# A change to a kernel

A Trainium2 kernel in Tile for eight cores. Each change is traced through the code before it is run; then its result is given, and at the end why.

## The inputs

From the reference program:

~~~python
kernel_name = 'mk_early_fusion_d1_tok_img512_r4_da2184'
~~~

The reference program's inputs, by name, type and shape, before any split over the cores:

~~~text
x: bfloat16 [16, 3, 224, 224]
txt: bfloat16 [16, 128, 128]
L0_tok_W: bfloat16 [128, 2352]
L0_tok_b: bfloat16 [128]
L0_tok_class_token: bfloat16 [1, 128]
L0_tok_pos_embed: bfloat16 [65, 128]
L0_attn_Wqk: bfloat16 [128, 256]
L0_attn_bqk: bfloat16 [256]
L0_attn_lepe_w: bfloat16 [128, 1, 3]
L0_attn_lepe_b: bfloat16 [128]
L0_ffn_gate_w: bfloat16 [8, 128]
L0_ffn_biases: bfloat16 [8]
L0_ffn_w1: bfloat16 [8, 128, 256]
L0_ffn_w3: bfloat16 [8, 128, 256]
L0_ffn_w2: bfloat16 [8, 256, 128]
L0_ffn_sw1: bfloat16 [128, 256]
L0_ffn_sw3: bfloat16 [128, 256]
L0_ffn_sw2: bfloat16 [256, 128]
~~~

## The kernel

This version passes the check below.

~~~python
import ml_dtypes
import numpy as np
from concourse import bass, mybir
from concourse.libnrt import PhysicalAddress, get_dma_mask_from_physical, physical_to_logical_core_id
BF = mybir.dt.bfloat16
F32 = mybir.dt.float32
ACT = mybir.ActivationFunctionType
ALU = mybir.AluOpType
ENG = mybir.EngineType
D = (0, 1, 0, 0, 2)
CH = ((0, 226), (226, 386))
TOK = (6, 7)
ORDER = (
    "G.8.1.0 G.5.0.1 G.0.1.2 G.6.1.3 TH..0. S.5.0. U.8.1.4 G.1.0.5 S.0.1. G.7.0.1 S.1.0. U.8.0.2 S.8.1. "
    "G.2.1.5 S.6.1. CT..0.0 H.8.1. S.7.0. L.0.0.3 CC..0. L.1.0.4 C.8.0. T.8.1. X.0.0. G.0.0.1 S.2.1. G.1.1.0 "
    "G.8.0.2 X.1.0. S.0.0. U.0.0.5 U.0.1.3 S.8.0. G.2.0.1 H.0.0. U.1.0.4 S.1.1. P.8.0. U.1.1.2 H.0.1. S.2.0. "
    "G.4.0.0 G.7.1.5 H.1.0. C.1.1. T.0.0. G.6.0.1 S.7.1. P.1.1. X.2.0. G.4.1.3 S.4.0. T.8.0. G.3.0.2 S.6.0. "
    "X.3.0. U.2.0.4 T.1.1. S.3.0. U.3.0.5 X.4.0. G.3.1.0 C.2.0. T.0.1. U.4.0.1 X.5.0. C.3.0. U.4.1.2 P.2.0. "
    "U.2.1.4 H.4.0. T.1.0. S.3.1. U.5.0.5 C.2.1. X.6.0. U.5.1.0 T.4.0. X.7.0. S.4.1. P.3.0. U.6.0.1 H.5.0. "
    "U.3.1.4 U.7.0.3 C.3.1. H.6.0. T.2.0. T.5.0. P.2.1. T.3.0. H.7.0. U.7.1.5 T.6.0. P.3.1. H.4.1. C.7.1. "
    "G.5.1.4 T.7.0. S.5.1. T.2.1. T.4.1. EA..0. P.7.1. U.6.1.1 T.3.1. H.5.1. TA..0.3 H.6.1. YA..0. T.5.1. "
    "T.7.1. EB..0. T.6.1. TB..0. YB..0."
)
N = 193
NP = 194
NT = 2 * N
def input_shard_spec():
    ax = ("core_a", "core_b", "hbm")
    return {"x": (ax, None, None, None), "txt": (ax, None, None)}
def _chip(arm):
    first = int(arm) % 128 // 8 * 8
    return range(first, first + 8)
def _root_of(arm):
    rank = arm.logical % 8
    zero = arm.logical - rank
    return rank, next(p for p in _chip(arm) if physical_to_logical_core_id(p, arm.node_id_4) == zero)
def _tables():
    inv = 1.0 / 10000.0 ** (np.arange(8) / 8.0)
    ang = np.outer(np.arange(N), inv)
    cos, sin = np.cos(ang), np.sin(ang)
    cp = np.arange(128)
    s, h, j = cp // 64, (cp // 8) % 8, cp % 8
    sgn = np.where(s == 0, -1.0, 1.0)[:, None]
    cosT, sinT = cos[:, j].T, sin[:, j].T * sgn
    mask = (h[:, None] == (cp // 16)[None, :]).astype(np.float64)
    jj = np.arange(64) % 8
    ctab = np.zeros((128, 6, 64))
    for z, rows in enumerate((slice(65, 193), slice(0, 65))):
        n = len(cos[rows])
        ctab[:n, 3 * z] = cos[rows][:, jj]
        ctab[:n, 3 * z + 1] = -sin[rows][:, jj]
        ctab[:n, 3 * z + 2] = sin[rows][:, jj]
    f = lambda cols: np.concatenate(cols, 1).astype(ml_dtypes.bfloat16)
    return f([ctab.reshape(128, 384)]), f([mask, cosT, sinT])
def kernel(tc, ins, outs):
    nc = tc.nc
    out = outs[0]
    groups = [list(range(8))]
    t1, t2 = _tables()
    t1_d = nc.inline_tensor(t1, name="t1")
    t2_d = nc.inline_tensor(t2, name="t2")
    with (
        tc.tile_pool(name="sb", bufs=1) as sp,
        tc.tile_pool(name="wk", bufs=3) as wp,
        tc.tile_pool(name="ps", bufs=6, space=bass.MemoryType.PSUM) as pp,
        tc.tile_pool(name="po", bufs=1, space=bass.MemoryType.PSUM) as po,
        tc.manual_schedule(engines={ENG.PE, ENG.Activation, ENG.DVE, ENG.Pool, ENG.SP}),
    ):
        def bank(shape, dt=F32, nm="bk"):
            return pp.tile(list(shape), dt, name=nm, tag="bk")
        def sb(shape, dt, nm):
            return sp.tile(list(shape), dt, name=nm)
        nc.scalar.preload_act_table_set("natural_log_exp_and_others")
        txt = sb([128, 256], BF, "txt")
        nc.sync.dma_start(out=txt[:], in_=ins["txt"].rearrange("b (p t) c -> (b p) (t c)", t=2))
        W = sb([128, 2352], BF, "W")
        nc.scalar.dma_start(out=W[:], in_=ins["L0_tok_W"][:, :])
        X = sb([84, 4160], BF, "X")
        Wqk = sb([128, 256], BF, "Wqk")
        def load_x(eng, b, c):
            eng.dma_start(
                out=X[c * 28:(c + 1) * 28, b * 2048:(b + 1) * 2048].rearrange("p (h w) -> p h w", w=256),
                in_=bass.AP(ins["x"], (b * 3 + c) * 50176 - 32 * b, [[224, 28], [6272, 8], [1, 256]]),
            )
        load_x(nc.sync, 0, 0)
        load_x(nc.scalar, 0, 1)
        load_x(nc.sync, 0, 2)
        nc.scalar.dma_start(out=Wqk[:], in_=ins["L0_attn_Wqk"][:, :])
        load_x(nc.sync, 1, 0)
        load_x(nc.sync, 1, 1)
        load_x(nc.sync, 1, 2)
        T1 = sb([128, 384], BF, "T1")
        nc.sync.dma_start(out=T1[:], in_=t1_d[:, :])
        T2 = sb([128, 514], BF, "T2")
        nc.sync.dma_start(out=T2[:], in_=t2_d[:, :])
        w1 = sb([128, 9, 256], BF, "w1")
        w3 = sb([128, 9, 256], BF, "w3")
        w2 = sb([128, 9, 2, 128], BF, "w2")
        nc.sync.dma_start(out=w1[:, 8], in_=ins["L0_ffn_sw1"][:, :])
        nc.sync.dma_start(out=w3[:, 8], in_=ins["L0_ffn_sw3"][:, :])
        nc.sync.dma_start(out=w2[:, 8], in_=ins["L0_ffn_sw2"].rearrange("(p t) d -> p t d", t=2))
        nc.sync.dma_start(out=w1[:, 0:8], in_=ins["L0_ffn_w1"][:].rearrange("e d h -> d e h"))
        nc.sync.dma_start(out=w3[:, 0:8], in_=ins["L0_ffn_w3"][:].rearrange("e d h -> d e h"))
        nc.sync.dma_start(out=w2[:, 0:8], in_=ins["L0_ffn_w2"][:].rearrange("e (p t) d -> p e t d", t=2))
        idf = sb([128, 128], F32, "idf")
        nc.gpsimd.memset(idf[:], 0.0)
        nc.gpsimd.affine_select(
            out=idf[:], in_=idf[:], pattern=[[-1, 128]], compare_op=ALU.not_equal, fill=1.0, base=0, channel_multiplier=1
        )
        onesm = sb([128, 128], BF, "onesm")
        nc.vector.memset(onesm[:], 1.0 / 128.0)
        zer = sb([128, 512], BF, "zer")
        nc.vector.memset(zer[:].bitcast(F32), 0.0)
        bqk = sb([2, 256], BF, "bqk")
        nc.vector.memset(bqk[:], 1.0)
        idb = sb([128, 128], BF, "idb")
        nc.vector.tensor_copy(idb[:], idf[:])
        cen = sb([128, 128], BF, "cen")
        nc.vector.tensor_tensor(cen[:], idb[:], onesm[:], ALU.subtract)
        swp = sb([128, 128], BF, "swp")
        nc.vector.tensor_copy(swp[:, 0:64], idb[:, 64:128])
        nc.vector.tensor_copy(swp[:, 64:128], idb[:, 0:64])
        ones = sb([128, 512], BF, "ones")
        nc.vector.memset(ones[:], 1.0)
        epsL = sb([128, 1], F32, "epsL")
        nc.vector.memset(epsL[:], 1e-5)
        epsD = sb([128, 1], F32, "epsD")
        nc.vector.memset(epsD[:], N * 1e-6)
        onef = sb([1, 1], F32, "onef")
        nc.vector.memset(onef[:], 1.0)
        neg1 = sb([128, 1], F32, "neg1")
        nc.vector.memset(neg1[:], -1.0)
        nc.gpsimd.dma_start(out=bqk[0:1], in_=ins["L0_attn_bqk"][:].unsqueeze(0))
        rows = sb([75, 128], BF, "rows")
        lbr = sb([1, 128], BF, "lbr")
        nc.gpsimd.dma_start(out=lbr[:], in_=ins["L0_attn_lepe_b"][:].unsqueeze(0))
        nc.gpsimd.dma_start(out=rows[65:66], in_=ins["L0_tok_b"][:].unsqueeze(0))
        nc.gpsimd.dma_start(out=rows[66:67], in_=ins["L0_tok_class_token"][:, :])
        nc.gpsimd.dma_start(out=rows[0:65], in_=ins["L0_tok_pos_embed"][:, :])
        nc.gpsimd.dma_start(out=rows[67:75], in_=ins["L0_ffn_gate_w"][:, :])
        lw = sb([128, 3], BF, "lw")
        nc.gpsimd.dma_start(out=lw[:], in_=ins["L0_attn_lepe_w"].rearrange("c o k -> c (o k)"))
        gb = sb([97, 8], BF, "gb")
        nc.gpsimd.dma_start(out=gb[:], in_=ins["L0_ffn_biases"][:].unsqueeze(0).broadcast_to([97, 8]))
        lwf = sb([128, 3], F32, "lwf")
        dg = sb([128, 3, 128], BF, "dg")
        mask, cosT, sinT = T2[:, 0:128], T2[:, 128:128 + N], T2[:, 321:321 + N]
        ctab = T1[:].rearrange("p (k f) -> p k f", k=6)
        A = lambda dt, nm: sb([128, 2, NP], dt, nm)
        hT, hTb, hc, sq, lnv, rstd = A(F32, "hT"), A(BF, "hTb"), A(F32, "hc"), A(BF, "sq"), A(F32, "lnv"), A(F32, "rstd")
        xlo, xn, xnb, qe, q, qc, qs = A(BF, "xlo"), A(F32, "xn"), A(BF, "xnb"), A(F32, "qe"), A(BF, "q"), A(BF, "qc"), A(BF, "qs")
        h2b, hc2, sq2 = A(BF, "h2b"), A(F32, "hc2"), A(BF, "sq2")
        ln2, rs2 = A(F32, "ln2"), A(F32, "rs2")
        lnd, rec, md0, att = sb([97, 4, 8], F32, "lnd"), sb([97, 4, 8], F32, "rec"), sb([128, 2, 8], BF, "md0"), sb([97, 2, 2, 128], BF, "att")
        for a in (q, qc, qs):
            nc.gpsimd.memset(a[:, :, N:NP], 1.0)
        x2, h2 = sb([128, 2, N], BF, "x2f"), sb([128, 2, N], F32, "h2f")
        recv = [sb([128, 8, 256], BF, f"recv{b}") for b in range(2)]
        yos = [po.tile([128, 512], F32, name=f"yo{b}") for b in range(2)]
        yof = yos[0][:]
        yts = [yos[i][:, 0:hi - lo] for i, (lo, hi) in enumerate(CH)]
        rows_ = [(hi - lo) // 2 for lo, hi in CH]
        yo1 = yos[0][:rows_[1], 0:256].rearrange("p (i d) -> p i d", i=2)
        kvp = yos[1][:, 0:256].rearrange("p (b d) -> p b d", b=2)
        Wq = sb([128, 128], BF, "Wq")
        bq = sb([2, 128], BF, "bq")
        Wk = Wqk[:, 128:256].rearrange("p (h s j) -> p s h j", s=2, j=8)
        bk = bqk[:, 128:256].rearrange("p (h s j) -> p s h j", s=2, j=8)
        def dummy(k, n=512):
            for _ in range(k):
                nc.tensor.matmul(yof[:, :n], lhsT=onesm[:], rhs=zer[:, :n], start=True, stop=True)
        def ln_a(lo, hi):
            n = hi - lo
            sl = slice(lo, hi)
            cm = bank([128, 2, 2, n], nm="cm")
            nc.tensor.matmul(cm[:, 0], lhsT=cen[:], rhs=hTb[:, :, sl], start=True, stop=True)
            nc.tensor.matmul(cm[:, 1], lhsT=onesm[:], rhs=hTb[:, :, sl], start=True, stop=True)
            nc.scalar.activation(sq[:, :, sl], cm[:, 0], ACT.Square)
            return cm[:, 1]
        def ln_b(lo, hi):
            sl = slice(lo, hi)
            vp = bank([128, 2, hi - lo], nm="vp")
            nc.tensor.matmul(vp[:], lhsT=onesm[:], rhs=sq[:, :, sl], start=True, stop=True)
            nc.scalar.activation(lnv[:, :, sl], vp[:], ACT.Ln, bias=epsL[:])
        def ln_c(lo, hi):
            sl = slice(lo, hi)
            nc.scalar.activation(rstd[:, :, sl], lnv[:, :, sl], ACT.Exp, scale=-0.5)
        def centre(lo, hi, src, mp):
            sl = slice(lo, hi)
            nc.vector.tensor_tensor(hc[:, :, sl], src[:, :, sl], mp, ALU.subtract)
        def biases(n):
            kp = bank([128, 2, 128], nm="kp")
            qp = bank([128, 2, n], nm="qp")
            for b in range(2):
                nc.tensor.matmul(kp[:n, b], lhsT=ones[0:2, :n], rhs=bk, start=b == 0, stop=False, skip_group_check=True)
            nc.tensor.matmul(qp[:], lhsT=bq[:], rhs=ones[0:2, 0:2 * n].rearrange("p (b n) -> p b n", b=2), start=True, stop=False, skip_group_check=True)
            return kp, qp
        def norm(lo, hi):
            sl = slice(lo, hi)
            nc.vector.tensor_tensor(xnb[:, :, sl], hc[:, :, sl], rstd[:, :, sl], ALU.mult)
            nc.gpsimd.tensor_tensor(xn[:, :, sl], hc[:, :, sl], rstd[:, :, sl], ALU.mult)
            nc.gpsimd.tensor_tensor(xlo[:, :, sl], xn[:, :, sl], xnb[:, :, sl], ALU.subtract)
        def attn_a(lo, hi, kp, qp):
            n = hi - lo
            sl = slice(lo, hi)
            for b in range(2):
                nc.tensor.matmul(kp[:n, b], lhsT=xnb[:, b, sl], rhs=Wk, start=False, stop=True, skip_group_check=True)
            nc.tensor.matmul(qp[:], lhsT=Wq[:], rhs=xnb[:, :, sl], start=False, stop=True, skip_group_check=True)
            vps = bank([128, 2, 128], BF, nm="vps")
            for b in range(2):
                nc.tensor.transpose(vps[:n, b], xnb[:, b, sl], idb[:])
            return vps
        def attn_b(lo, hi, kp, qp, vps, mid=lambda: None, late=lambda f: f()):
            n = hi - lo
            sl = slice(lo, hi)
            first = lo > 0
            ke = wp.tile([128, 2, 128], F32, name="ke")
            k = wp.tile([128, 2, 128], BF, name="k")
            v = wp.tile([128, 2, 128], BF, name="v")
            kc = wp.tile([128, 2, 128], BF, name="kc")
            ks = wp.tile([128, 2, 128], BF, name="ks")
            ti = 0 if first else 3
            nc.scalar.activation(ke[:n], kp[:n], ACT.Exp, bias=neg1[:n])
            mid()
            nc.scalar.activation(qe[:, :, sl], qp[:], ACT.Exp, bias=neg1[:])
            late(lambda: nc.scalar.copy(v[:n], vps[:n]))
            nc.vector.scalar_tensor_tensor(k[:n], ke[:n], 1.0, kp[:n], ALU.min, ALU.max)
            nc.gpsimd.tensor_tensor(
                ks[:n, :, 64:128], k[:n, :, 0:64], ctab[:n, ti + 2].unsqueeze(1).broadcast_to([n, 2, 64]), ALU.mult)
            return k, kc, ks, v
        def attn_b2(lo, hi, qp, k, kc, ks, v):
            n = hi - lo
            sl = slice(lo, hi)
            ti = 0 if lo > 0 else 3
            nc.vector.tensor_tensor(
                kc[:n].rearrange("p b (s f) -> p (b s) f", s=2), k[:n].rearrange("p b (s f) -> p (b s) f", s=2),
                ctab[:n, ti].unsqueeze(1).broadcast_to([n, 4, 64]), ALU.mult)
            nc.vector.tensor_tensor(
                ks[:n, :, 0:64], k[:n, :, 64:128], ctab[:n, ti + 1].unsqueeze(1).broadcast_to([n, 2, 64]), ALU.mult)
            if lo == 0:
                nc.vector.scalar_tensor_tensor(q[:, :, sl], qe[:, :, sl], 1.0, qp[:], ALU.min, ALU.max)
        def text_q(qp):
            nc.vector.scalar_tensor_tensor(q[:, :, 65:N], qe[:, :, 65:N], 1.0, qp[:], ALU.min, ALU.max)
        def attn_c(lo, hi, k, kc, ks, v):
            n = hi - lo
            sl = slice(lo, hi)
            first = lo > 0
            st = dict(skip_group_check=True)
            for b in range(2):
                nc.tensor.matmul(ksp[:, b:b + 1], lhsT=k[:n, b], rhs=ones[:n, 0:1], start=first and b == 0, stop=not first, **st)
            for b in range(2):
                nc.tensor.matmul(kvp[:, b], lhsT=kc[:n, b], rhs=v[:n, b], start=first and b == 0, stop=False, **st)
            for b in range(2):
                nc.tensor.matmul(kvp[:, b], lhsT=ks[:n, b], rhs=v[:n, b], start=False, stop=not first, **st)
        def rope_w(lo, hi):
            n = hi - lo
            sl = slice(lo, hi)
            qw = bank([128, 2, n], nm="qw")
            nc.tensor.matmul(qw[:], lhsT=swp[:], rhs=q[:, :, sl], start=True, stop=True)
            cT = cosT[:, sl].unsqueeze(1).broadcast_to([128, 2, n])
            sT = sinT[:, sl].unsqueeze(1).broadcast_to([128, 2, n])
            nc.gpsimd.tensor_tensor(qc[:, :, sl], q[:, :, sl], cT, ALU.mult)
            return qw, sT
        def rope_q(lo, hi, qw, sT):
            nc.vector.tensor_tensor(qs[:, :, lo:hi], qw[:], sT, ALU.mult)
        def tap(k, lo, hi):
            for part in (xnb, xlo):
                for b in B2:
                    nc.tensor.matmul(acc[b][:, lo:hi], lhsT=dg[:, k], rhs=part[:, b, lo + k - 1:hi + k - 1], start=False, stop=True, skip_group_check=True)
        Wf = W[:].bitcast(F32).rearrange("p (c j) -> p c j", j=14)
        Xv = X[:].rearrange("p (b r) -> p b r", b=2)[:, :, 0:2048].rearrange("p b (h w) -> p b h w", w=256)
        wts = []
        def w_turn(g):
            m = min(4, 14 - 4 * g)
            wps = bank([84, 4, 128], nm="wps")
            for t in range(m):
                nc.tensor.transpose(wps[:, t], Wf[:, :, 4 * g + t], idf[:])
            wt = sb([84, 4, 128], F32, f"wt{g}")
            wts.append((m, wt, wps))
        def w_evac(g, eng):
            m, wt, wps = wts[g]
            if eng == "v":
                nc.vector.tensor_copy(wt[:, :m], wps[:, :m])
            else:
                nc.scalar.copy(wt[:, :m], wps[:, :m])
        B2 = range(2)
        md = sb([128, 2, 128], BF, "md")
        maskb = mask.unsqueeze(1).broadcast_to([128, 2, 128])
        dummy(4)
        tp = bank([128, 2, 128], BF)
        for t in range(2):
            nc.tensor.transpose(tp[:, t], txt[:, 128 * t:128 * t + 128], idb[:])
        dummy(1)
        nc.vector.tensor_copy(hTb[:, :, 65:N].rearrange("c b (p t) -> c b p t", t=2), tp[:].rearrange("c t (b p) -> c b p t", b=2))
        perm = lambda o, i: nc.vector.tensor_copy(
            o.rearrange("p (s h j) -> p s h j", s=2, j=8), i.rearrange("p (h s j) -> p s h j", s=2, j=8))
        mp = ln_a(65, N)
        centre(65, N, hTb, mp)
        dummy(1)
        ln_b(65, N)
        perm(Wq[:], Wqk[:, 0:128])
        perm(bq[:], bqk[:, 0:128])
        for g in range(4):
            w_turn(g)
        w_evac(0, "s")
        ln_c(65, N)
        rp = bank([128, 75], BF, nm="rp")
        rT = sb([128, 75], F32, "rT")
        posT, bT, clsT, gT = rT[:, 0:65], rT[:, 65:66], rT[:, 66:67], rT[:, 67:75]
        pe = bank([128, 2, 8, 8], nm="pe")
        def patches(b, lo, hi):
            for j in range(lo, hi):
                wtb = wts[j // 8][1][:].bitcast(BF).rearrange("p a (h t) -> p a h t", t=2)
                rhs = Xv[:, b, :, j:j + 197:28]
                nc.tensor.matmul(pe[:, b], lhsT=wtb[:, j % 8 // 2, :, j % 2], rhs=rhs, start=j == 0 and b == 0, stop=j == 27, skip_group_check=True)
        w_evac(1, "v")
        w_evac(2, "s")
        patches(0, 0, 8)
        nc.tensor.transpose(rp[:], rows[:], idb[:75, :75])
        nc.scalar.copy(rT[:], rp[:])
        norm(65, N)
        w_evac(3, "v")
        nc.vector.tensor_copy(lwf[:], lw[:])
        for b in range(2):
            nc.gpsimd.tensor_tensor(hTb[:, b, 0:1], clsT, posT[:, 0:1], ALU.mult)
            nc.gpsimd.tensor_tensor(hT[:, b, 0:1], clsT, posT[:, 0:1], ALU.mult)
        for k in range(3):
            nc.vector.tensor_scalar(dg[:, k], idb[:], lwf[:, k:k + 1], None, ALU.mult)
        patches(1, 0, 8)
        for lo, hi in ((8, 16), (16, 28)):
            for b in range(2):
                patches(b, lo, hi)
        kp, qp = biases(128)
        vps = attn_a(65, N, kp, qp)
        pos = posT[:, 1:65].unsqueeze(1).broadcast_to([128, 2, 64])
        pev = pe[:].rearrange("p b h w -> p b (h w)")
        nc.vector.scalar_tensor_tensor(hTb[:, :, 1:65], pev, bT, pos, ALU.add, ALU.mult)
        nc.vector.scalar_tensor_tensor(hT[:, :, 1:65], pev, bT, pos, ALU.add, ALU.mult)
        hlo = sb([128, 2, 65], BF, "hlo")
        nc.gpsimd.tensor_tensor(hlo[:], hT[:, :, 0:65], hTb[:, :, 0:65], ALU.subtract)
        def turn():
            mp = ln_a(0, 65)
            centre(0, 65, hT, mp)
        after = []
        kk = attn_b(65, N, kp, qp, vps, turn, after.append)
        acc = [bank([128, N], nm=f"acc{b}") for b in B2]
        for b in B2:
            nc.tensor.matmul(acc[b][:, 65:N], lhsT=idb[:], rhs=hTb[:, b, 65:N], start=True, stop=True, skip_group_check=True)
        tap(0, 66, N)
        ln_b(0, 65)
        ln_c(0, 65)
        after[0]()
        tap(1, 65, N)
        qp_text = qp
        kp, qp = biases(65)
        ksp = bank([128, 2], nm="ksp")
        attn_b2(65, N, qp_text, *kk)
        norm(0, 65)
        text_q(qp_text)
        vps = attn_a(0, 65, kp, qp)
        attn_c(65, N, *kk)
        qwt, sTt = rope_w(65, N)
        tap(2, 65, N - 1)
        for b in B2:
            for part in (hTb[:, b, 0:65], hlo[:, b]):
                nc.tensor.matmul(acc[b][:, 0:65], lhsT=idb[:], rhs=part, start=False, stop=True, skip_group_check=True)
        for b in B2:
            nc.tensor.matmul(acc[b][:], lhsT=lbr[:], rhs=ones[0:1, 0:N], start=False, stop=True, skip_group_check=True)
        tap(1, 0, 65)
        tap(0, 1, 66)
        tap(2, 0, 65)
        kk = attn_b(0, 65, kp, qp, vps)
        attn_b2(0, 65, qp, *kk)
        attn_c(0, 65, *kk)
        qw, sT = rope_w(0, 65)
        dp = bank([97, 4, 8], nm="dp")
        nc.vector.tensor_tensor(md0[:], mask[:, ::16].unsqueeze(1).broadcast_to([128, 2, 8]), ksp[:].unsqueeze(2).broadcast_to([128, 2, 8]), ALU.mult)
        half = lambda u: slice(97 * u, 97 * u + 97)
        for i in range(4):
            nc.tensor.matmul(dp[:, i], lhsT=q[:, i // 2, half(i % 2)], rhs=md0[:, i // 2], start=i == 0, stop=True, skip_group_check=True)
        nc.scalar.activation(lnd[:], dp[:], ACT.Ln, bias=epsD[:97])
        nc.scalar.activation(rec[:], lnd[:], ACT.Exp, scale=-1.0)
        rope_q(65, N, qwt, sTt)
        nc.vector.tensor_tensor(md[:], kvp, maskb, ALU.mult)
        rope_q(0, 65, qw, sT)
        nm = [bank([97, 2, 128], nm=f"nm{b}") for b in B2]
        for u in (1, 0):
            for b in B2:
                nc.tensor.matmul(nm[b][:, u], lhsT=qc[:, b, half(u)], rhs=md[:, b], start=u == 1, stop=False, skip_group_check=True)
                nc.tensor.matmul(nm[b][:, u], lhsT=qs[:, b, half(u)], rhs=md[:, b], start=False, stop=True, skip_group_check=True)
        dummy(2)
        nc.gpsimd.memset(h2b[:, :, N:NP], 0.0)
        xf = A(F32, "xf")
        nc.gpsimd.memset(xf[:, :, N:NP], 0.0)
        for b in B2:
            nc.gpsimd.memset(recv[b][:].bitcast(F32), 0.0)
        cm2, vp2 = [], []
        for b in B2:
            nc.vector.tensor_tensor(
                att[:, b].rearrange("p u (h e) -> p (u h) e", h=8), nm[b][:].rearrange("p u (h e) -> p (u h) e", h=8),
                rec[:, 2 * b:2 * b + 2].rearrange("p u h -> p (u h)").unsqueeze(2).broadcast_to([97, 16, 16]), ALU.mult)
        for b in B2:
            for u in B2:
                m = 97 - u
                nc.tensor.matmul(acc[b][:, 97 * u:97 * u + m], lhsT=att[:m, b, u], rhs=idb[:m, :m], start=False, stop=True, skip_group_check=True)
            nc.scalar.copy(h2b[:, b, 0:N], acc[b][:])
            cm2.append(bank([128, 256], nm=f"cm2{b}"))
            nc.tensor.matmul(cm2[b][:, :NP], lhsT=cen[:], rhs=h2b[:, b], start=True, stop=True)
            nc.scalar.activation(sq2[:, b], cm2[b][:, :NP], ACT.Square)
        mean2 = bank([128, 2, 256], nm="mean2")
        nc.tensor.matmul(mean2[:, :, :NP], lhsT=onesm[:], rhs=h2b[:], start=True, stop=True)
        vp2 = [bank([128, 256], nm=f"vp2{b}") for b in B2]
        for b in B2:
            nc.vector.tensor_copy(h2[:, b], acc[b][:])
        for b in B2:
            nc.tensor.matmul(vp2[b][:, :NP], lhsT=onesm[:], rhs=sq2[:, b], start=True, stop=True)
            nc.vector.tensor_tensor(hc2[:, b, 0:N], h2[:, b], mean2[:, b, :N], ALU.subtract)
        for b in B2:
            nc.scalar.activation(ln2[:, b], vp2[b][:, :NP], ACT.Ln, bias=epsL[:])
        for b in B2:
            nc.scalar.activation(rs2[:, b], ln2[:, b], ACT.Exp, scale=-0.5)
        dummy(D[4])
        for b in B2:
            nc.vector.tensor_tensor(xf[:, b, 0:N], hc2[:, b, 0:N], rs2[:, b, 0:N], ALU.mult)
        nc.gpsimd.tensor_tensor(x2[:, 0], hc2[:, 0, 0:N], rs2[:, 0, 0:N], ALU.mult)
        nc.vector.tensor_tensor(x2[:, 1], hc2[:, 1, 0:N], rs2[:, 1, 0:N], ALU.mult)
        nc.scalar.preload_act_table_set("silu_and_others")
        sm = lambda shape, nm: sb(shape, F32, nm)
        y = sb([128, 2, 256], BF, "y")
        x2f = x2[:].rearrange("p b n -> p (b n)")
        h2f = h2[:].rearrange("p b n -> p (b n)")
        sb_, mx, mb = (sm([97, 4, 8], nm) for nm in ("sb_", "mx", "mb"))
        g1, g2, th, u_ = sm([97, 4, 8], "g1"), sm([97, 4, 8], "g2"), sm([97, 4, 2], "th"), sm([97, 4, 2], "u_")
        du, su, ru = (sm([97, 4], nm) for nm in ("du", "su", "ru"))
        comb = sb([97, 4, 8], BF, "comb")
        scls = [bank([97, 2, 8], nm="scl") for _ in B2]
        def logits(b, u):
            nc.tensor.matmul(scls[b][:, u], lhsT=xf[:, b, 97 * u:97 * u + 97], rhs=gT, start=u == 0, stop=True, skip_group_check=True)
        def ranks(b):
            for u in B2:
                nc.vector.max(mx[:, 2 * b + u], scls[b][:, u])
            nc.vector.tensor_tensor(sb_[:, 2 * b:2 * b + 2], scls[b][:], gb[:].unsqueeze(1).broadcast_to([97, 2, 8]), ALU.add)
            for u in B2:
                nc.vector.max(mb[:, 2 * b + u], sb_[:, 2 * b + u])
        def weigh():
            b8 = lambda a: a.broadcast_to([97, 4, 8])
            nc.gpsimd.tensor_tensor(du[:], th[:, :, 0], th[:, :, 1], ALU.subtract)
            nc.vector.tensor_tensor(g1[:], sb_[:], b8(mb[:, :, 0:1]), ALU.is_ge)
            nc.gpsimd.tensor_tensor(g1[:], g1[:], b8(du[:].unsqueeze(2)), ALU.mult)
            nc.vector.tensor_scalar(u_[:], th[:], 1.0, 1e-30, ALU.add, ALU.max)
            nc.vector.tensor_tensor(g2[:], sb_[:], b8(mb[:, :, 1:2]), ALU.is_ge)
            nc.vector.tensor_tensor(su[:], u_[:, :, 0], u_[:, :, 1], ALU.add)
            nc.vector.tensor_tensor(g2[:], g2[:], b8(u_[:, :, 1:2]), ALU.mult)
            nc.vector.reciprocal(ru[:], su[:])
            nc.vector.tensor_tensor(g1[:], g1[:], g2[:], ALU.add)
            nc.vector.tensor_tensor(comb[:], g1[:], b8(ru[:].unsqueeze(2)), ALU.mult)
        xes = sb([128, 8, NT], BF, "xes")
        cT_ = sb([8, NT], BF, "cT_")
        cbc = sb([128, 8, NT], BF, "cbc")
        ysb = [sb([128, hi - lo], BF, f"ysb{c}") for c, (lo, hi) in enumerate(CH)]
        banks = [bank([128, 512], nm="mb") for _ in range(6)]
        at, sl, hid, done, toks = {}, {}, {}, [0, 0], 0
        im = lambda a: a.rearrange("p (b u) n -> p b (u n)", b=2)[:, :, 0:N]
        pair = lambda ap, c: ap[:, 0:2 * (CH[c][1] - CH[c][0])].rearrange("p (t n) -> p t n", t=2)
        four = lambda ap: ap[:, 0:388].rearrange("p (i n) -> p i n", i=4)
        def moe(op, e, c, k):
            nonlocal toks
            lo, hi = CH[c]
            if k is not None:
                at[op, e, c] = banks[k]
            if op in "GU":
                w, rhs = (w1, x2f[:, lo:hi]) if op == "G" else (w3, x2f[:, lo:hi] if e == 8 else xes[:, e, lo:hi])
                for t in range(2):
                    nc.tensor.matmul(pair(at[op, e, c], c)[:, t], lhsT=w[:, e, t::2], rhs=rhs, start=t == 0, stop=t == 1, skip_group_check=True)
            elif op == "S":
                sl[e, c] = sb([128, 2, hi - lo], BF, f"sl{e}_{c}")
                nc.scalar.activation(sl[e, c][:], pair(at["G", e, c], c), ACT.Silu)
            elif op == "H":
                hid[e, c] = wp.tile([128, 2, 256], BF, name="hid", bufs=8)[:, :, :hi - lo]
                nc.vector.tensor_tensor(hid[e, c], pair(at["U", e, c], c), sl[e, c][:], ALU.mult)
            elif op == "C":
                hid[e, c] = wp.tile([128, 2, 256], BF, name="bs", bufs=8)[:, :, :hi - lo]
                nc.scalar.copy(hid[e, c], pair(at["U", e, c], c))
            elif op == "P":
                nc.gpsimd.tensor_tensor(hid[e, c], hid[e, c], sl[e, c][:], ALU.mult)
            elif op == "T":
                tok = c == 1 and e in TOK
                if not tok:
                    done[c] += 1
                for t in range(2):
                    if not tok:
                        nc.tensor.matmul(yts[c], lhsT=w2[:, e, t], rhs=hid[e, c][:, t], start=done[c] == 1 and t == 0, stop=t == 1, skip_group_check=True)
                        continue
                    for i in range(2):
                        nc.tensor.matmul(yo1[:, i], lhsT=hid[e, c][:, t, i::2], rhs=w2[:, e, t], start=toks == 0, stop=t == 1, skip_group_check=True)
                        toks += 1
            elif op == "L":
                for i in range(4):
                    nc.tensor.matmul(four(at[op, e, c])[:, i], lhsT=comb[:, i, e:e + 1].broadcast_to([97, 128]), rhs=idb[:97, :97], start=i == 0, stop=True, skip_group_check=True)
            elif op == "X" and e < 2:
                nc.vector.tensor_tensor(xes[:, e].rearrange("p (b n) -> p b n", b=2), x2[:], im(four(at["L", e, c])), ALU.mult)
            elif op == "X":
                nc.vector.tensor_tensor(xes[:, e], x2f, cbc[:, e], ALU.mult)
            elif op == "TH":
                nc.scalar.activation(th[:], mx[:, :, 0:2], ACT.Tanh, scale=0.5)
                weigh()
            elif op == "CT":
                for i in range(4):
                    nc.tensor.matmul(four(at[op, e, c])[:8, i], lhsT=comb[:, i], rhs=idb[:97, :97], start=i == 0, stop=True, skip_group_check=True)
            elif op == "CC":
                nc.vector.tensor_copy(cT_[:].rearrange("p (b n) -> p b n", b=2), im(four(at["CT", e, c])[:8]))
                for x in range(2, 8):
                    nc.sync.dma_start(out=cbc[:, x], in_=cT_[x:x + 1].unsqueeze(1).broadcast_to([1, 128, NT]))
            elif op in ("EA", "EB"):
                c = "AB".index(op[1])
                nc.vector.tensor_tensor(ysb[c][:], yts[c], h2f[:, slice(*CH[c])], ALU.add)
            elif op == "TA":
                for i in range(2):
                    nc.tensor.matmul(at[op, e, c][:rows_[0], 128 * i:128 * i + 128], lhsT=ysb[0][:, i::2], rhs=idb[:], start=i == 0, stop=True, skip_group_check=True)
            elif op == "YA":
                nc.scalar.copy(y[:rows_[0], 0], at["TA", e, c][:rows_[0], 0:256])
                send(0)
            elif op == "TB":
                for i in range(2):
                    nc.tensor.matmul(yo1[:, i], lhsT=ysb[1][:, i::2], rhs=idb[:], start=toks == 0, stop=True, skip_group_check=True)
                    toks += 1
            elif op == "YB":
                nc.vector.tensor_copy(y[:rows_[1], 1, 0:128], yo1[:, 0])
                nc.scalar.copy(y[:rows_[1], 1, 128:256], yo1[:, 1])
                send(1)
            else:
                assert False, op
        with tc.collective(replica_groups=groups, shared_outs=[recv[0][:], recv[1][:]], sems=2) as cc:
            def send(b):
                for arm in tc.SwitchCoreId([ENG.Pool]):
                    rank, root = _root_of(arm)
                    if rank == 0:
                        tot = sum(bin(get_dma_mask_from_physical(p_, root)).count("1") for p_ in _chip(arm) if p_ != root)
                        if b == 0:
                            cc.wait_entry_barrier(synchronizes=[])
                        cc.wait_inc(cc.sems[b], tot, acquire=[recv[b][:]])
                    else:
                        pa = PhysicalAddress.from_phys(root, node_id=arm.node_id_4)
                        cc.remote_dma(
                            recv[b][:rows_[b], rank], y[:rows_[b], b], remote_sem=cc.sems[b], pid=pa.pnc, routing_id=pa.rid,
                            dma_engine_mask=get_dma_mask_from_physical(int(arm) % 128, root),
                        )
            steps = [step.split(".") for step in ORDER.split()]
            for b, u in ((0, 0), (0, 1), (1, 0)):
                logits(b, u)
            ranks(0)
            for i, (op, e, c, k) in enumerate(steps):
                if i == 1:
                    logits(1, 1)
                    ranks(1)
                moe(op, int(e) if e else 0, int(c), int(k) if k else None)
        o = out[:].rearrange("(r b) n d -> r (b n) d", b=2)
        for arm in tc.SwitchCoreId([ENG.SP]):
            if arm.logical % 8 == 0:
                for b in B2:
                    tok2 = o[:, slice(*CH[b])].rearrange("r (p t) d -> p r (t d)", t=2)
                    nc.sync.dma_start(out=tok2[:, 0], in_=y[:rows_[b], b])
                    nc.sync.dma_start(out=tok2[:, 1:8], in_=recv[b][:rows_[b], 1:8])
~~~

## The check

Each version is built for the chip and then run in the instruction-level simulator with its race detector on. The run must end, and the outputs must be finite and agree with the reference within bounds. A version can fail by a data race, a semaphore race, a deadlock, NaN or inf, wrong values, a read of memory that it has not written, or a refusal by the build. The simulator fills memory that was never written with NaN and refuses most reads of bytes that still belong to an earlier tile. Tile gives a tile its slot at its first write; tiles of one tag take their slots in the order in which the code first writes them, while other ready work may be reordered; a deadlock over slots is found when the kernel is built.

## Change 1, to the kernel above

~~~diff
--- before.py
+++ after.py
@@ -189,28 +189,27 @@
             sl = slice(lo, hi)
             nc.vector.tensor_tensor(hc[:, :, sl], src[:, :, sl], mp, ALU.subtract)
         def biases(n):
-            kp = bank([128, 2, 128], nm="kp")
-            qp = bank([128, 2, n], nm="qp")
-            for b in range(2):
-                nc.tensor.matmul(kp[:n, b], lhsT=ones[0:2, :n], rhs=bk, start=b == 0, stop=False, skip_group_check=True)
-            nc.tensor.matmul(qp[:], lhsT=bq[:], rhs=ones[0:2, 0:2 * n].rearrange("p (b n) -> p b n", b=2), start=True, stop=False, skip_group_check=True)
-            return kp, qp
+            kq = bank([128, 4, 128], nm="kq")
+            for b in range(2):
+                nc.tensor.matmul(kq[:n, b], lhsT=ones[0:2, :n], rhs=bk, start=b == 0, stop=False, skip_group_check=True)
+            nc.tensor.matmul(kq[:, 2:4, 0:n], lhsT=bq[:], rhs=ones[0:2, 0:2 * n].rearrange("p (b n) -> p b n", b=2), start=False, stop=False, skip_group_check=True)
+            return kq
         def norm(lo, hi):
             sl = slice(lo, hi)
             nc.vector.tensor_tensor(xnb[:, :, sl], hc[:, :, sl], rstd[:, :, sl], ALU.mult)
             nc.gpsimd.tensor_tensor(xn[:, :, sl], hc[:, :, sl], rstd[:, :, sl], ALU.mult)
             nc.gpsimd.tensor_tensor(xlo[:, :, sl], xn[:, :, sl], xnb[:, :, sl], ALU.subtract)
-        def attn_a(lo, hi, kp, qp):
+        def attn_a(lo, hi, kq):
             n = hi - lo
             sl = slice(lo, hi)
             for b in range(2):
-                nc.tensor.matmul(kp[:n, b], lhsT=xnb[:, b, sl], rhs=Wk, start=False, stop=True, skip_group_check=True)
-            nc.tensor.matmul(qp[:], lhsT=Wq[:], rhs=xnb[:, :, sl], start=False, stop=True, skip_group_check=True)
+                nc.tensor.matmul(kq[:n, b], lhsT=xnb[:, b, sl], rhs=Wk, start=False, stop=True, skip_group_check=True)
+            nc.tensor.matmul(kq[:, 2:4, 0:n], lhsT=Wq[:], rhs=xnb[:, :, sl], start=False, stop=True, skip_group_check=True)
             vps = bank([128, 2, 128], BF, nm="vps")
             for b in range(2):
                 nc.tensor.transpose(vps[:n, b], xnb[:, b, sl], idb[:])
             return vps
-        def attn_b(lo, hi, kp, qp, vps, mid=lambda: None, late=lambda f: f()):
+        def attn_b(lo, hi, kq, vps, mid=lambda: None, late=lambda f: f()):
             n = hi - lo
             sl = slice(lo, hi)
             first = lo > 0
@@ -220,11 +219,11 @@
             kc = wp.tile([128, 2, 128], BF, name="kc")
             ks = wp.tile([128, 2, 128], BF, name="ks")
             ti = 0 if first else 3
-            nc.scalar.activation(ke[:n], kp[:n], ACT.Exp, bias=neg1[:n])
+            nc.scalar.activation(ke[:n], kq[:n, 0:2], ACT.Exp, bias=neg1[:n])
             mid()
-            nc.scalar.activation(qe[:, :, sl], qp[:], ACT.Exp, bias=neg1[:])
+            nc.scalar.activation(qe[:, :, sl], kq[:, 2:4, 0:n], ACT.Exp, bias=neg1[:])
             late(lambda: nc.scalar.copy(v[:n], vps[:n]))
-            nc.vector.scalar_tensor_tensor(k[:n], ke[:n], 1.0, kp[:n], ALU.min, ALU.max)
+            nc.vector.scalar_tensor_tensor(k[:n], ke[:n], 1.0, kq[:n, 0:2], ALU.min, ALU.max)
             nc.gpsimd.tensor_tensor(
                 ks[:n, :, 64:128], k[:n, :, 0:64], ctab[:n, ti + 2].unsqueeze(1).broadcast_to([n, 2, 64]), ALU.mult)
             return k, kc, ks, v
@@ -238,9 +237,9 @@
             nc.vector.tensor_tensor(
                 ks[:n, :, 0:64], k[:n, :, 64:128], ctab[:n, ti + 1].unsqueeze(1).broadcast_to([n, 2, 64]), ALU.mult)
             if lo == 0:
-                nc.vector.scalar_tensor_tensor(q[:, :, sl], qe[:, :, sl], 1.0, qp[:], ALU.min, ALU.max)
+                nc.vector.scalar_tensor_tensor(q[:, :, sl], qe[:, :, sl], 1.0, qp[:, 2:4, 0:n], ALU.min, ALU.max)
         def text_q(qp):
-            nc.vector.scalar_tensor_tensor(q[:, :, 65:N], qe[:, :, 65:N], 1.0, qp[:], ALU.min, ALU.max)
+            nc.vector.scalar_tensor_tensor(q[:, :, 65:N], qe[:, :, 65:N], 1.0, qp[:, 2:4, 0:128], ALU.min, ALU.max)
         def attn_c(lo, hi, k, kc, ks, v):
             n = hi - lo
             sl = slice(lo, hi)
@@ -330,8 +329,8 @@
         for lo, hi in ((8, 16), (16, 28)):
             for b in range(2):
                 patches(b, lo, hi)
-        kp, qp = biases(128)
-        vps = attn_a(65, N, kp, qp)
+        kq = biases(128)
+        vps = attn_a(65, N, kq)
         pos = posT[:, 1:65].unsqueeze(1).broadcast_to([128, 2, 64])
         pev = pe[:].rearrange("p b h w -> p b (h w)")
         nc.vector.scalar_tensor_tensor(hTb[:, :, 1:65], pev, bT, pos, ALU.add, ALU.mult)
@@ -342,7 +341,7 @@
             mp = ln_a(0, 65)
             centre(0, 65, hT, mp)
         after = []
-        kk = attn_b(65, N, kp, qp, vps, turn, after.append)
+        kk = attn_b(65, N, kq, vps, turn, after.append)
         acc = [bank([128, N], nm=f"acc{b}") for b in B2]
         for b in B2:
             nc.tensor.matmul(acc[b][:, 65:N], lhsT=idb[:], rhs=hTb[:, b, 65:N], start=True, stop=True, skip_group_check=True)
@@ -350,14 +349,16 @@
         ln_b(0, 65)
         ln_c(0, 65)
         after[0]()
+        dummy(1)
         tap(1, 65, N)
-        qp_text = qp
-        kp, qp = biases(65)
+        dummy(1, 256)
+        qp_text = kq
+        kq = biases(65)
         ksp = bank([128, 2], nm="ksp")
         attn_b2(65, N, qp_text, *kk)
         norm(0, 65)
         text_q(qp_text)
-        vps = attn_a(0, 65, kp, qp)
+        vps = attn_a(0, 65, kq)
         attn_c(65, N, *kk)
         qwt, sTt = rope_w(65, N)
         tap(2, 65, N - 1)
@@ -369,8 +370,8 @@
         tap(1, 0, 65)
         tap(0, 1, 66)
         tap(2, 0, 65)
-        kk = attn_b(0, 65, kp, qp, vps)
-        attn_b2(0, 65, qp, *kk)
+        kk = attn_b(0, 65, kq, vps)
+        attn_b2(0, 65, kq, *kk)
         attn_c(0, 65, *kk)
         qw, sT = rope_w(0, 65)
         dp = bank([97, 4, 8], nm="dp")
~~~

### Trace

1. The hunks in order.
 - `biases`: tiles `kp` and `qp` become one `kq = bank([128, 4, 128])`, 4*128*4 = 2048 bytes, one whole bank of tag `bk`. The q bias matmul changes from `start=True` to `start=False`.
 - `attn_a`: K goes to `kq[:n, b]`, q to `kq[:, 2:4, 0:n]`, `vps` unchanged.
 - `attn_b`: reads `kq[:n, 0:2]` and `kq[:, 2:4, 0:n]`.
 - `attn_b2`, `text_q`: q read through `qp[:, 2:4, ...]`.
 - Call sites: `kq`, `qp_text = kq`.
 - Two added dummies around `tap(1, 65, N)`, writing `yof`.
 - No semaphore or collective is touched.

2. Names and shapes. `text_q(qp_text)` gets the first `kq` and reads `[:, 2:4, 0:128]`, shape [128,2,128], matching `q[:, :, 65:N]`. `attn_b2(0, 65, kq, *kk)` reads `[:, 2:4, 0:65]`, matching `q[:, :, 0:65]`. `attn_b2(65, N, qp_text, ...)` skips the q line because `lo == 0` is false. `ones[0:2, 0:130]` as [2,2,65] matches the strided output. Each DVE instruction has one PSUM input (`qe` and `ke` are SBUF). All of these are legal.

3. Added dummies. `dummy(1)` and `dummy(1, 256)` write `yos[0]` from `onesm` and `zer`, both set long before. `kvp` is in `yos[1]`, and `ksp` is a `bk` tile. The first real use of `yos[0]` is the expert T matmuls, much later, with `start=True` on the first. PE order alone separates them, since nothing reads the dummy output.

4. Bank sharing inside `kq`. ACT reads `kq` for `ke` and `qe`; DVE reads it for `k`. Could these collide? Tile serializes same-bank accesses of two engines within a tensor, so `k` follows `qe`. Does that close a cycle? `qe` sits on ACT after the Square of `turn()`, which needs `cm` matmuls, which need `hTb[:, :, 0:65]` from DVE instructions issued earlier and from `clsT` products on Pool. None needs `k`. It only lengthens the chain.

5. Slots of tag `bk`, six of them. First writes in order: tp, cm(text), vp(text), four wps, pe, rp, kq(text), vps(text), cm(0,65), acc0, acc1, vp(0,65), kq(65), vps(65), ksp, qw. At kq(65) the last six are kq(text), vps(text), cm, acc0, acc1, vp; acc0 and acc1 live on. Does kq(65) deadlock waiting for a slot? `cm` ends at `centre`, `vp` at the Ln, vps(text) at `after[0]()`, all before it. Even if it waits for kq(text), `text_q` needs DVE `norm(0, 65)`, which needs `centre(0, 65)` and `ln_c(0, 65)`, both fed by PE work placed before `biases(65)`. No cycle exists.

6. Written bits for `biases(128)`. The first K matmul has M = 128 and `start=True`: the Trainium skill's PSUM page says this clears the whole 2 KiB bank on the quadrants the matmul writes, here all four. The b=1 and q matmuls with `start=False` find bits clear and overwrite; `attn_a` then adds. The text half is right.

7. Written bits for `biases(65)`. The starting matmul is `kq[:n, b]` with n = 65, so M = 65. It clears ceil(65/32)*32 = 96 partitions, 0 to 95. The q matmul has `lhsT=bq[:]`, 128 columns, so it writes partitions 0 to 127, columns 256..320 and 384..448. On partitions 96..127 nothing in this group cleared the bits, and the matmul is now `start=False`. In the old code `qp` had its own bank and `start=True` on 128 partitions. So the result there depends on what the slot's previous holder left.

8. Previous holder, case by case, for quadrant 3.
 - kq(text): all 512 columns have bits set by M = 128 writes (K fills 0..255, q 256..511), so all 130 q columns would add onto the text q values. A plain rotation of six gives exactly this slot, as kq(text) is six first writes earlier.
 - cm(0,65): two `start=True` matmuls of 130 columns; the second clears the bank and sets columns 130..259. Columns 256..259 overlap, so four tokens of batch 0 would gain stale means.
 - vp(0,65): sets 0..129 only; no overlap, clean.
 - vps(text): bf16 transposes filling 512 bytes, fp32 columns 0..127; clean.

9. Which one is it? The printed lines do not state the allocator's choice. Freed oldest first, program order gives: kq(text) slot 3, vps(text) 4, cm 5, acc0 2, acc1 0, vp 1; `centre` frees slot 5 before the Ln and `after[0]()` free the others, so kq(65) lands on cm's slot. Rotation lands on kq(text). Taking the most recently freed slot lands on a clean one.

10. Consequence. The stale values are finite fp32 results, so no NaN arises. They go through `qe` and the min/max into `q[96:128, b, 0:65]`, then into `dp`, `qc`, `qw`, the attention and the router's top-2 choice. On kq(text) the error is of the size of q itself. On cm it is four columns of channel means, possibly small. A complaint about touching an earlier tile's bytes is imaginable, but the accumulation is a PE write, not an ordinary read.

11. The second half's K columns: b=1 `start=False` is also M = 65, inside the cleared quadrants, and only 65 partitions are read. Those are correct.

12. Weighing. Races, slots, shapes and space close. The remaining fault is the q group without its own `first_mm`, whose quadrant 96..127 is not covered by the M = 65 clear. Two of three plausible slot orders give stale accumulation, one of them grossly; a clean slot or small stale means would let it pass. The forecast is finite wrong values.

Verdict before the run: it gives wrong values (chance of passing: 35 in 100).

### Result

The version read memory that it had not written, or went out of bounds.

~~~text
concourse.bass_interp.WorkerFailure: Worker process crashed during simulation: 1 (exit code 1), 2 (exit code 1), 3 (exit code 1), 4 (exit code 1), 5 (exit code 1), 6 (exit code 1), 7 (exit code 1), 8 (exit code 1)
Worker 1 raised RuntimeError: Attempt to read data for psum tensor kq_377 (id: 18) accessed memory that's potentially conflicting with
- cm_350 (line 70, id: 14)
(The other workers' errors are in this exception's `raised`, and on stderr.)
~~~

## Trying a fix

Step 7 found the fault, and step 9 named the slot. kq_377 (id 18) is likely the kq of biases(65); cm_350 (id 14), four bank tiles earlier, is likely cm(0,65). Its bits on partitions 96 to 127 survive the M = 65 clear, so the q bias adds.

~~~diff
--- before.py
+++ after.py
@@ -191,7 +191,7 @@
         def biases(n):
             kq = bank([128, 4, 128], nm="kq")
-            for b in range(2):
-                nc.tensor.matmul(kq[:n, b], lhsT=ones[0:2, :n], rhs=bk, start=b == 0, stop=False, skip_group_check=True)
-            nc.tensor.matmul(kq[:, 2:4, 0:n], lhsT=bq[:], rhs=ones[0:2, 0:2 * n].rearrange("p (b n) -> p b n", b=2), start=False, stop=False, skip_group_check=True)
+            nc.tensor.matmul(kq[:, 2:4, 0:n], lhsT=bq[:], rhs=ones[0:2, 0:2 * n].rearrange("p (b n) -> p b n", b=2), start=True, stop=False, skip_group_check=True)
+            for b in range(2):
+                nc.tensor.matmul(kq[:n, b], lhsT=ones[0:2, :n], rhs=bk, start=False, stop=False, skip_group_check=True)
             return kq
         def norm(lo, hi):
~~~

The q bias matmul writes all 128 partitions, so with start=True and issued first it clears all four quadrants of the bank. Both K bias matmuls then find clear bits in columns 0 to 255 and overwrite, and attn_a adds to both parts. The tile stays one bank and the count of tiles does not change. What remains is a slot or ordering fault behind the first one; the six-slot count makes that unlikely. Chance of passing: 91 in 100.

The patched version passed the check.

The run confirms that clearing all four quadrants first removes the refusal; the patched version was not run on a chip. The patch cures the fault: the order of the three bias matmuls and their flags are right for n = 65 and n = 128. It gives up nothing of the change, and the code shows no other place to mend. Step 9 did not name the slot, as the try says it did: it left it open between `cm`, `kq` of the text half and a clean holder, and the choice of `cm` rests on the message. In the order of the `bank` calls, only `cm` of `ln_a(0, 65)` and `kq` of `biases(65)` lie four apart, as ids 14 and 18 do.

## Why change 1 failed

By the Trainium skill's PSUM page, a starting matmul clears written bits in its bank only on the 32-partition quadrants that it writes. Before the change, q had its own bank, and its `start=True` matmul wrote all 128 partitions, so it cleared what it later added to.

On a chip, by the same page, the old means would be added to four q columns of 32 channels, with no error (not run): wrong data, whether or not beyond the check's bounds.

The trace in hindsight. Steps 6 to 9 reached the cause, including columns 256 to 259. Step 10 went wrong: "A complaint about touching an earlier tile's bytes is imaginable, but the accumulation is a PE write, not an ordinary read." It assumed that the checker treats an accumulating matmul as a pure write. The stated check "refuses most reads of bytes that still belong to an earlier tile", and `start=False` on a set bit must read the old value to add to it. By that rule either bad slot of step 8 leads to a refusal before any output is compared.

Step 12 then let "small stale means" count towards a pass, which that rule excludes, and it forecast finite wrong values where the run stops before any comparison.

Step 9's oldest-freed-first order agrees with the message, though the allocator's rule is not printed. Step 5's conclusion of no deadlock held: the failing version was built and simulated, and the patched version, with the same tiles, passed.

To carry over. When two accumulation groups are merged into one bank, check that the single `start=True` matmul is issued first and writes every 32-partition quadrant the later `start=False` matmuls write. Where it does not, the bits are as the bank's previous holder left them: an add onto a set bit takes in that holder's data on a chip, and counts in this checker as a read of that tile.
